# A change to a kernel

A Trainium2 kernel in raw Bass. Each change is traced through the code before it is run; then its result is given, and at the end why.

## The inputs

From the reference program:

~~~python
kernel_name = 'mk_recurrent_d4_jaxref_r8_35a37f'
~~~

The reference program's inputs, by name, type and shape:

~~~text
L0_attn_x: float32 [8, 512, 128]
L0_attn_qkv_w: float32 [384, 128]
L0_attn_qkv_b: float32 [384]
L0_attn_kn_g: float32 [8]
L0_attn_kn_b: float32 [8]
L0_attn_vn_g: float32 [8]
L0_attn_vn_b: float32 [8]
L0_attn_temperature: float32 [16, 1, 1]
L0_attn_attn_bias: float32 [16, 8, 8]
L0_attn_p1_w: float32 [128, 128]
L0_attn_p1_b: float32 [128]
L0_attn_p2_w: float32 [128, 128]
L0_attn_p2_b: float32 [128]
L0_ffn_gate_w: float32 [128, 8]
L0_ffn_gate_b: float32 [8]
L0_ffn_sh_w1: float32 [128, 512]
L0_ffn_sh_b1: float32 [512]
L0_ffn_sh_w2: float32 [512, 128]
L0_ffn_sh_b2: float32 [128]
L0_ffn_ew1: float32 [8, 128, 512]
L0_ffn_eb1: float32 [8, 512]
L0_ffn_ew2: float32 [8, 512, 128]
L0_ffn_eb2: float32 [8, 128]
L1_attn_W_in: float32 [128, 256]
L1_attn_b_in: float32 [256]
L1_attn_A: float32 [128]
L1_attn_C: float32 [128]
L1_attn_W_out: float32 [128, 128]
L1_attn_b_out: float32 [128]
L1_ffn_wr: float32 [128, 8]
L1_ffn_br: float32 [8]
L1_ffn_w1: float32 [8, 128, 512]
L1_ffn_b1: float32 [8, 512]
L1_ffn_w2: float32 [8, 512, 128]
L1_ffn_b2: float32 [8, 128]
L2_attn_Wq: float32 [128, 1024]
L2_attn_Wk: float32 [128, 1024]
L2_attn_Wv: float32 [128, 1024]
L2_attn_Wo: float32 [1024, 128]
L2_attn_rel_emb: float32 [32, 16]
L2_ffn_gate_w: float32 [8, 128]
L2_ffn_gate_b: float32 [8]
L2_ffn_w0: float32 [8, 256, 128]
L2_ffn_b0: float32 [8, 256]
L2_ffn_w1: float32 [8, 256, 128]
L2_ffn_b1: float32 [8, 256]
L2_ffn_w2: float32 [8, 128, 256]
L2_ffn_b2: float32 [8, 128]
L3_attn_Wq: float32 [128, 128]
L3_attn_bq: float32 [128]
L3_attn_Wk: float32 [128, 128]
L3_attn_bk: float32 [128]
L3_attn_Wv: float32 [128, 128]
L3_attn_bv: float32 [128]
L3_attn_Wo: float32 [128, 128]
L3_attn_bo: float32 [128]
L3_ffn_w_gate: int32 [384, 128]
L3_ffn_w_up: int32 [384, 128]
L3_ffn_w_down: int32 [128, 384]
~~~

## The kernel

This version passes the check below. Parts that the changes do not touch are left out, as marked.

~~~python
from contextlib import ExitStack
import numpy as np
import concourse.bass as bass
from concourse import mybir
F32 = mybir.dt.float32
I32 = mybir.dt.int32
F32R = mybir.dt.float32r
BF16 = mybir.dt.bfloat16
ALU = mybir.AluOpType
ACT = mybir.ActivationFunctionType
AX = mybir.AxisListType
P = 128
SEQ = 512
TPS = SEQ // P
HEADS = 16
EPS = 1e-5
LOWEST = -1e30
# ... lines 18 to 20 left out
ROWS = 256
# ... lines 22 to 24 left out
ROW = P + 2
# ... lines 26 to 29 left out
    def __init__(self, sem, depth=0, per=1):
        self.sem, self.depth, self.per = sem, depth, per
# ... lines 32 to 35 left out
class Link:
    def __init__(self, eng, sem, base=0):
        self.eng, self.sem, self.base, self.n = eng, sem, base, 0
    def __call__(self, ins):
        self.n += 1
        ins.then_inc(self.sem, 1)
        self.eng.wait_ge(self.sem, self.base + self.n)
class Stage:
    def __init__(self, k, name, ctx):
        self.k, self.name, self.ctx = k, name, ctx
    def sem(self, n):
        sem = self.ctx.enter_context(self.k.nc.semaphore(f"{self.name}_{n}"))
        self.k.stale.append(sem)
        return sem
    def count(self, n, depth=0, per=1):
        return Count(self.sem(n), depth, per)
    def sb(self, n, shape, dt=F32):
        return self.ctx.enter_context(self.k.nc.sbuf_tensor(f"{self.name}_{n}", shape, dt))
# ... lines 54 to 81 left out
def setup_block(k, loads):
    nc = k.nc
    with ExitStack() as ctx:
        st = Stage(k, "setup", ctx)
# ... lines 86 to 94 left out
        def _(pool):
# ... lines 96 to 99 left out
            link(nc.gpsimd.affine_select(out=k.ident[:], in_=k.ident[:], compare_op=ALU.not_equal, fill=1.0,
                                         base=0, pattern=[[-1, P]], channel_multiplier=1))
            link(nc.gpsimd.memset(k.block_diag[:], 1.0))
            link(nc.gpsimd.affine_select(out=bd, in_=bd, compare_op=ALU.is_ge, fill=0.0, base=0,
                                         pattern=[[-8, HEADS + 2], [0, 8]], channel_multiplier=1))
            link(nc.gpsimd.affine_select(out=bd, in_=bd, compare_op=ALU.is_ge, fill=0.0, base=7,
                                         pattern=[[8, HEADS + 2], [0, 8]], channel_multiplier=-1))
            link(nc.gpsimd.memset(k.before[:], 1.0))
            link(nc.gpsimd.affine_select(out=k.before[:], in_=k.before[:], compare_op=ALU.is_ge, fill=0.0, base=-1,
                                         pattern=[[1, P]], channel_multiplier=-1))
# ... lines 110 to 132 left out
        st = Stage(k, name, ctx)
# ... lines 134 to 160 left out
        st = Stage(k, name, ctx)
# ... lines 162 to 191 left out
def gather(k, sp, b, top, dst):
    rows = k.answers[k.n_sorted * k.LAYER_ROWS - 2 * k.NT * P:k.n_sorted * k.LAYER_ROWS, :].rearrange("(t p j) d -> p t j d", p=P, j=2)
    sp.dma_start(dst, rows[:, b * TPS:(b + 1) * TPS, 0:top, :]).then_inc(k.got[b], 16)
    k.n_got[b] += 16
def norm_block(k, name, combine, router=None, logits=None, keep=None, top=0, stage=None, bias=None):
    nc, NB = k.nc, k.NB
    RING = 4
    HALF = NB // 2
    with ExitStack() as ctx:
        st = Stage(k, name, ctx)
# ... lines 202 to 208 left out
        rows = st.sb("rows", [P, RING, TPS, 2, P]) if top == 2 else None
        xg = st.sb("xg", [P, RING, TPS, P]) if keep is None else None
        E = router.shape[1] if router is not None else 0
        turn_ps, logit_ps, flip_ps = k.banks[0:4], k.banks[4], k.banks[5:8]
# ... lines 213 to 352 left out
def route_block(k, name, logits, bias, top, kind, rows, layer, table=None):
    nc, T, E = k.nc, k.NT, EXPERTS
    n_tiles, most = slot_tiles(T * P, top), T * P // ROWS
    with ExitStack() as ctx:
        st = Stage(k, name, ctx)
# ... lines 358 to 389 left out
        def _(dve):
# ... lines 391 to 399 left out
            link(V.tensor_tensor(logits[:], logits[:], bias[:].unsqueeze(1).to_broadcast([P, T, E]), ALU.add))
# ... lines 401 to 409 left out
            rev_b = rev[:, :].unsqueeze(1).to_broadcast([P, T, E])
            for j in range(top):
# ... lines 412 to 415 left out
                if j == 0:
                    link(V.tensor_copy(rows[:, :, P + 1], tie[:]))
# ... lines 418 to 443 left out
            link(V.tensor_tensor(more[:], count.unsqueeze(2).to_broadcast([P, E, most]),
                                 steps[:].unsqueeze(1).to_broadcast([P, E, most]), ALU.is_gt))
# ... lines 446 to 451 left out
            link(V.scalar_tensor_tensor(place[:], first[:].unsqueeze(2).to_broadcast([P, E, T]), float(ROWS), place[:],
# ... lines 453 to 457 left out
            link(V.tensor_tensor(past[:], tile_no[:].unsqueeze(2).to_broadcast([P, n_tiles, E]),
                                 end[:].unsqueeze(1).to_broadcast([P, n_tiles, E]), ALU.is_ge))
# ... lines 460 to 463 left out
        def rank(pe):
            pe.wait_ge(counted, 1)
            nc.tensor.matmul(within[:, 0:E * T], k.before[:], flat(chosen), start=True, stop=True).then_inc(ranked, 1)
# ... lines 467 to 500 left out
def sorted_experts_block(k, name, top, chunks, func, packed, layer, gated=False):
# ... lines 502 to 507 left out
    width, most = packed.shape[2], k.most
    DEEP, ROW_DEEP, AT_DEEP, AHEAD = 4, 6, 8, 2
    with ExitStack() as ctx:
        st = Stage(k, name, ctx)
# ... lines 512 to 523 left out
        hidden, down, read = st.sem("hidden"), st.sem("down"), st.sem("read")
# ... lines 525 to 529 left out
        def _(sp):
            def load_rows(i):
# ... lines 532 to 534 left out
                rows = k.slots[i * ROWS:(i + 1) * ROWS, :].rearrange("(h p) d -> p h d", p=P)
                sp.dma_start(xs[:, i % ROW_DEEP], rows).then_inc(x_in[i % ROW_DEEP], 16)
# ... lines 537 to 552 left out
        def _(pool):
# ... lines 554 to 559 left out
            nc.gpsimd.iota(own[:], pattern=[[ROWS, most], [P, HALVES]], base=layer * k.LAYER_ROWS, channel_multiplier=1,
# ... lines 561 to 567 left out
        def _(pe):
# ... lines 569 to 573 left out
            def up_chunk(n):
# ... lines 575 to 578 left out
                if n >= ring:
                    pe.wait_ge(hidden, n - ring + 1)
# ... lines 581 to 585 left out
            def down_chunk(n):
                i, c = n // chunks, n % chunks
                pe.wait_ge(hidden, n + 1)
# ... lines 589 to 591 left out
                for h in range(HALVES):
                    ins = nc.tensor.matmul(down_ps[i % 2][:, h * P:(h + 1) * P], hT[:, n % (2 * chunks), h * P:(h + 1) * P],
                                           w[:, i % DEEP, at:at + P], start=(c == 0 and h == 0), stop=(c == chunks - 1),
                                           skip_group_check=True)
# ... lines 596 to 607 left out
        def _(act):
            for n in range(LAST + 1):
# ... lines 610 to 613 left out
                if gated:
                    if n >= 2:
                        act.wait_ge(hidden, n - 1)
                    nc.scalar.activation(gate[:, n % 2, :], up_ps[n % ring * 2 + 1][:, 0:ROWS], ACT.Silu,
                                         bias=bias).then_inc(gated_s, 1)
                else:
                    if n >= 2 * chunks:
                        act.wait_ge(down, n - 2 * chunks + 1)
                    nc.scalar.activation(hT[:, n % (2 * chunks), :], up_ps[n % ring][:, 0:ROWS], func, bias=bias).then_inc(hidden, 1)
        @block.vector
        def _(dve):
# ... lines 625 to 629 left out
            def answer(i):
# ... lines 631 to 634 left out
                nc.vector.tensor_tensor(y[:, i % Y_DEEP], down_ps[i % 2][:, 0:ROWS].rearrange("p (h d) -> p h d", d=P),
                                        b2.unsqueeze(1).to_broadcast([P, HALVES, P]), ALU.add).then_inc(read, 1)
            def name_rows(i):
                dve.wait_ge(x_in[i % ROW_DEEP], 16 * (i // ROW_DEEP + 1))
                marks = xs[:, i % ROW_DEEP]
                nc.vector.scalar_tensor_tensor(named[:, i % AT_DEEP], marks[:, :, P + 1], k.host[:, i:i + 1], marks[:, :, P],
                                               ALU.not_equal, ALU.add).then_inc(named_s, 1)
# ... lines 642 to 651 left out
            for n in range(LAST + 1):
# ... lines 653 to 655 left out
                if gated:
# ... lines 657 to 660 left out
                    nc.vector.scalar_tensor_tensor(hT[:, n % (2 * chunks), :], up_ps[n % ring * 2][:, 0:ROWS],
                                                   w[:, i % DEEP, b0:b0 + 1], gate[:, n % 2, :], ALU.add,
                                                   ALU.mult).then_inc(hidden, 1)
# ... lines 664 to 669 left out
def shared_block(k, name, chunks, func, w1, w2, b1, b2, xn, stage):
    nc, NB = k.nc, k.NB
    RING = 4
    LAST = NB * chunks - 1
    with ExitStack() as ctx:
        st = Stage(k, name, ctx)
        hT = st.sb("hT", [P, 2 * chunks, SEQ])
        rows = st.sb("rows", [P, RING, TPS, 2, P])
        based, dense, half_sum, summed = st.sem("based"), st.sem("dense"), st.sem("half_sum"), st.sem("summed")
        up, hidden, down = st.sem("up"), st.sem("hidden"), st.sem("down")
# ... lines 680 to 683 left out
        def _(sp):
            for b in range(NB):
                if b >= RING:
                    sp.wait_ge(summed, b - RING + 1)
                gather(k, sp, b, 2, rows[:, b % RING])
        @block.tensor
        def _(pe):
            def up_chunk(n):
# ... lines 692 to 694 left out
                if n >= 4:
                    pe.wait_ge(hidden, n - 3)
                nc.tensor.matmul(up_ps[n % 4][:], w1[:, c * P:(c + 1) * P], cols(k.xnT, b), start=True, stop=True).then_inc(up, 1)
            def down_chunk(n):
                b, c = n // chunks, n % chunks
                pe.wait_ge(hidden, n + 1)
                if c == 0 and b >= 2:
                    pe.wait_ge(dense, b - 1)
                for t in range(TPS):
                    ins = nc.tensor.matmul(down_ps[b % 2][:, t * P:(t + 1) * P], hT[:, n % (2 * chunks), t * P:(t + 1) * P],
                                           w2[:, c, :], start=(c == 0 and t == 0), stop=(c == chunks - 1), skip_group_check=True)
# ... lines 706 to 713 left out
        def _(act):
            for n in range(LAST + 1):
# ... lines 716 to 718 left out
                nc.scalar.activation(hT[:, n % (2 * chunks), :], up_ps[n % 4][:], func,
                                     bias=b1[:, n % chunks:n % chunks + 1]).then_inc(hidden, 1)
        @block.vector
        def _(dve):
            ready(k, dve, stage)
            for b in range(NB):
                nc.vector.tensor_tensor(tiles(k.g, b), tiles(xn, b), b2[:, :].unsqueeze(1).to_broadcast([P, TPS, P]),
                                        ALU.add).then_inc(based, 1)
            for b in range(NB):
# ... lines 728 to 732 left out
                for j in range(2):
# ... lines 734 to 737 left out
                    for t in range(TPS):
                        tile = b * TPS + t
                        g = k.g[:, tile, :]
                        ins = nc.vector.scalar_tensor_tensor(g, rows[:, b % RING, t, j, :], k.share[:, j, tile:tile + 1], g,
                                                             ALU.mult, ALU.add)
                    ins.then_inc(summed if j else half_sum, 1)
def quantized_ffn_block(k, name, chunks, turned):
    nc, NB = k.nc, k.NB
    N = NB * chunks
    with ExitStack() as ctx:
        st = Stage(k, name, ctx)
# ... lines 749 to 756 left out
        up, gated, hidden, down = st.sem("up"), st.sem("gated"), st.sem("hidden"), st.sem("down")
# ... lines 758 to 762 left out
        def _(pe):
            def up_chunk(n):
# ... lines 765 to 771 left out
                if n >= 2:
                    pe.wait_ge(hidden, n - 1)
# ... lines 774 to 779 left out
            def down_chunk(n):
                b, c = n // chunks, n % chunks
                pe.wait_ge(hidden, n + 1)
                if c == 0 and b >= 2:
                    pe.wait_ge(silu, b - 1)
                for t in range(TPS):
                    ins = nc.tensor.matmul(down_ps[b % 2][:, t * P:(t + 1) * P], hT[:, b % 2, c, t * P:(t + 1) * P],
                                           turned[:, 2, c, :], start=(c == 0 and t == 0), stop=(c == chunks - 1),
                                           skip_group_check=True)
# ... lines 789 to 796 left out
        def _(act):
# ... lines 798 to 810 left out
            for n in range(N):
                b, c = n // chunks, n % chunks
                act.wait_ge(up, n + 1)
                if n >= 2:
                    act.wait_ge(hidden, n - 1)
# ... lines 816 to 822 left out
        def _(dve):
# ... lines 824 to 849 left out
            for n in range(N):
# ... lines 851 to 854 left out
                V.tensor_tensor(hT[:, b % 2, c, :], up_ps[n % 2 * 2][:], gate[:, n % 2, :], ALU.mult).then_inc(hidden, 1)
# ... lines 856 to 870 left out
def build_kernel(nc, inputs, out):
# ... lines 872 to 875 left out
    k.NB = inputs["L0_attn_x"].shape[0]
    k.NT = k.NB * TPS
    with ExitStack() as ctx:
        sb = lambda n, s, dt=F32: ctx.enter_context(nc.sbuf_tensor(n, s, dt))
# ... lines 880 to 886 left out
        k.before, k.ones = sb("before", [P, P], BF16), sb("ones", [P, P], BF16)
# ... lines 888 to 891 left out
        k.slots = nc.dram_tensor("slots", (most * ROWS, ROW), F32, kind="Internal").ap()
        k.answers = nc.dram_tensor("answers", (3 * k.LAYER_ROWS, P), F32, kind="Internal").ap()
# ... lines 894 to 900 left out
        bank = lambda j: ctx.enter_context(nc.psum_tensor(f"bank{j}", [P, SEQ], F32))
        first = [bank(j) for j in range(2)]
        k.pairs = [ctx.enter_context(nc.psum_tensor(f"pair{j}", [P, 2, SEQ], F32)) for j in range(2)]
        k.banks = first + [pair[:, j, :] for pair in k.pairs for j in range(2)] + [bank(j) for j in range(6, 8)]
        k.stale, k.sb = [], sb
        k.w = {1: weights1(k, sb), 3: weights3(k, sb)}
        def run(n, layer):
            with ExitStack() as inner:
                layer(k, lambda name, shape, dt=F32: inner.enter_context(nc.sbuf_tensor(f"L{n}_{name}", shape, dt)))
            retire_block(k)
        run(0, layer0)
        with ExitStack() as middle:
            k.w[2] = weights2(k, lambda name, shape, dt=F32: middle.enter_context(nc.sbuf_tensor(name, shape, dt)))
# ... lines 914 to 916 left out
def project_block(k, name, channel, token):
    nc, NB = k.nc, k.NB
    with ExitStack() as ctx:
        st = Stage(k, name, ctx)
# ... lines 921 to 923 left out
        width = token[0].shape[1]
# ... lines 925 to 966 left out
        def _(dve):
            tok_out.credit(dve)
            with dve.Fori(0, NB) as b:
                for j in range(n_tb):
                    dve.wait_ge(tok_mm.sem, tok_mm.at(b * n_tb + j))
                    nc.vector.tensor_tensor(
                        token[2][:, bass.ds(b * TPS + j * per_bank, per_bank), :],
                        tok_ps[j][:].rearrange("p (t w) -> p t w", w=width),
                        token[1].unsqueeze(1).to_broadcast([P, per_bank, width]), ALU.add).then_inc(tok_out.sem, 1)
def linear_attention_block(k, qT, kv, c, beside=None):
    nc, NB = k.nc, k.NB
    W, NG = 2 * P, TPS * 2 * HEADS
    with ExitStack() as ctx:
        st = Stage(k, "lin", ctx)
# ... lines 981 to 994 left out
        over = lambda v: v.unsqueeze(2).to_broadcast([P, NG, 8])
        rows = lambda v: v.unsqueeze(1).to_broadcast([P, TPS, W])
# ... lines 997 to 1004 left out
        def _(dve):
# ... lines 1006 to 1016 left out
            def scale(link, b, par):
# ... lines 1018 to 1020 left out
                link(V.tensor_tensor(cen[:, par], cen[:, par], rows(c["gamma"]), ALU.mult))
                V.tensor_tensor(cen[:, par], cen[:, par], rows(c["beta"]), ALU.add).then_inc(normed.sem, 1)
# ... lines 1023 to 1031 left out
            def finish(link, b, par):
# ... lines 1033 to 1035 left out
                V.tensor_tensor(s, s, c["p2_b"].unsqueeze(1).to_broadcast([P, TPS, P]), ALU.add).then_inc(stored.sem, 1)
# ... lines 1037 to 1043 left out
        def _(act):
# ... lines 1045 to 1050 left out
            def hidden(b, par):
# ... lines 1052 to 1054 left out
            per_pair(act, (square, take_root, hidden))
# ... lines 1056 to 1100 left out
def layer0(k, sb):
    nc, i = k.nc, k.i
    W = 2 * P
    rows = sb("rows", [P, k.NT, ROW])
    xn = rows[:, :, 0:P]
# ... lines 1106 to 1109 left out
    with ExitStack() as ctx:
        def tmp(name, shape, dt=F32):
            return ctx.enter_context(nc.sbuf_tensor(f"L0t_{name}", shape, dt))
# ... lines 1113 to 1132 left out
        def work(dve, link):
# ... lines 1134 to 1136 left out
            link(V.tensor_tensor(heads(bias[:]), heads(k.block_diag[:, 0:P]), ab[:].unsqueeze(1).to_broadcast([P, HEADS, 8]), ALU.mult))
            for j, dst in enumerate((gamma[:, 0:P], gamma[:, P:W], beta[:, 0:P], beta[:, P:W])):
                link(V.tensor_copy(heads(dst), gb[:, j, :].unsqueeze(1).to_broadcast([P, HEADS, 8])))
# ... lines 1140 to 1143 left out
        route_block(k, "L0route", k.logits, gate_b, 2, "softmax", rows, 0)
        project_block(k, "L0proj", [(wT[:, 0:P], bq[:], 1.0, qT)], (wT[:, P:3 * P], bkv[:], kv))
        linear_attention_block(k, qT, kv, dict(gamma=gamma[:], beta=beta[:], temp=temp[:], bias=bias[:], xn=xn,
                                               p1=wT[:, 3 * P:4 * P], p2=wT[:, 4 * P:5 * P], p1_b=p1_b[:], p2_b=p2_b[:]),
                               beside_mixer(k, rows, 2, [(4, expert_loads(k, 0, packed, raw)), (5, shared), (1, k.w[1]["loads"])], rest=True))
# ... lines 1149 to 1151 left out
def state_space_block(k, c, beside=None):
    nc, NB = k.nc, k.NB
    with ExitStack() as ctx:
        st = Stage(k, "ssm", ctx)
# ... lines 1156 to 1191 left out
        def _(dve):
# ... lines 1193 to 1195 left out
            with dve.Fori(0, NB // 2) as g:
                for par in range(2):
                    b = g * 2 + par
                    dve.wait_ge(ev.sem, ev.at(b * 2 + 1))
                    nc.vector.tensor_tensor_scan(h[:, par, :], c["decay"].to_broadcast([P, SEQ]), vg[:, par, 0, :], 0.0,
# ... lines 1201 to 1205 left out
                for par in range(2):
                    b = g * 2 + par
                    dve.wait_ge(outm.sem, outm.at(b))
                    nc.vector.tensor_tensor(tiles(k.s, b), out_ps[par][:].rearrange("p (t d) -> p t d", d=P),
                                            c["b_out"].unsqueeze(1).to_broadcast([P, TPS, P]), ALU.add).then_inc(stored.sem, 1)
# ... lines 1211 to 1232 left out
def layer1(k, sb):
# ... lines 1234 to 1236 left out
    with ExitStack() as ctx:
        rows = ctx.enter_context(nc.sbuf_tensor("L1t_rows", [P, k.NT, ROW], F32))
        norm_block(k, "L1norm", True, w["wr"], k.logits, rows[:, :, 0:P])
        route_block(k, "L1route", k.logits, w["br"], 1, "argmax", rows, 1)
        state_space_block(k, w, beside_mixer(k, rows, 1, [(6, expert_loads(k, 1, packed, raw)), (2, k.w[2]["loads"])]))
    turn_block(k, "L1pack", 6, [(packed[:, :, 8 * P:8 * P + 4], [raw[:]])])
    sorted_experts_block(k, "L1moe", 1, 4, ACT.Gelu, packed, 1)
BUCKETS, MAX_DISTANCE = 32, 128
# ... lines 1245 to 1247 left out
def bucket_ranges():
    rel = np.arange(-(SEQ - 1), SEQ)
    n = -rel
    half = BUCKETS // 2
    exact = half // 2
    upper = (n < 0).astype(np.int32) * half
    n = np.abs(n)
    ratio = np.log(np.maximum(n, 1).astype(np.float32) / np.float32(exact)) / np.float32(np.log(MAX_DISTANCE / exact))
    large = np.minimum(exact + (ratio * np.float32(half - exact)).astype(np.int32), half - 1)
# ... lines 1257 to 1259 left out
class Bias:
    EARLY = 8
    def __init__(self, k, ctx, rel_T, skewed):
        st = Stage(k, "bias", ctx)
# ... lines 1264 to 1272 left out
        self.flipped, self.moved = st.sem("flipped"), st.sem("moved")
        self.slopes_set, self.slope_made, self.slope_summed = (st.sem(n) for n in ("slopes_set", "slope_made", "slope_summed"))
        self.rows_filled, self.steady_stored = st.sem("rows_filled"), st.sem("steady_stored")
    def lay_out(self, dve):
        V = self.k.nc.vector
        for bucket, a, e in self.ranges:
            V.tensor_copy(self.spread[:, a:e], self.rel_T[:, bucket:bucket + 1].to_broadcast([HEADS, e - a])).then_inc(self.filled, 1)
# ... lines 1280 to 1285 left out
    def make(self, pool):
        G, steady = self.k.nc.gpsimd, self.steady
# ... lines 1288 to 1292 left out
        G.affine_select(out=self.slope[:], in_=self.slope[:], compare_op=ALU.is_equal, fill=0.0, base=0,
                        pattern=[[0, 2], [-1, HEADS]], channel_multiplier=1).then_inc(self.slope_made, 1)
        link = Link(pool, self.flip_made)
        link(G.memset(self.flip[:], 0.0))
        link(G.affine_select(out=self.flip[:], in_=self.flip[:], compare_op=ALU.not_equal, fill=1.0,
                             base=1 - P, pattern=[[1, P]], channel_multiplier=1))
        for j in range(2):
            G.iota(steady[j][:, j:4:2, :], pattern=[[0, 2], [1, SEQ]], base=0, channel_multiplier=0,
# ... lines 1301 to 1304 left out
    def fill_rows(self, act):
        act.wait_ge(self.slope_summed, 2)
        for j in range(2):
            for row, col in ((1 - j, 2 * j), (3 - j, 2 * j + 1)):
                self.k.nc.scalar.copy(self.steady[j][:, row, :], self.column[:, col:col + 1].to_broadcast([HEADS, SEQ])).then_inc(self.rows_filled, 1)
# ... lines 1310 to 1323 left out
    def turn(self, pe, n, bank, before):
        if n == 0:
            pe.wait_ge(self.flip_made, 2)
        if before is not None:
            pe.wait_ge(self.moved, before)
        pe.wait_ge(self.read[n // 2], 16)
        self.k.nc.tensor.matmul(bank[:, 0:self.HALF], self.flip[:], self.place(n), start=True, stop=True).then_inc(self.flipped, 1)
    def move(self, act, n, bank):
        act.wait_ge(self.flipped, n + 1)
        self.k.nc.scalar.copy(self.place(n), bank[:, 0:self.HALF]).then_inc(self.moved, 1)
def t5_attention_block(k, wq, wk, wv, wo, skewed, loads, late_loads):
    nc, NB = k.nc, k.NB
    PAIRS, HALF, RING = HEADS // 2, P // 2, 4
    STEPS = NB * PAIRS
    with ExitStack() as ctx:
        st = Stage(k, "t5", ctx)
# ... lines 1340 to 1353 left out
        scored, biased, expd, turned = st.sem("scored"), st.sem("biased"), st.sem("expd"), st.sem("turned")
        moved = [st.sem("moved0"), st.sem("moved1")]
        mixed, inverted, widened = st.sem("mixed"), st.sem("inverted"), st.sem("widened")
# ... lines 1357 to 1362 left out
        rows = [slice(h * HALF, (h + 1) * HALF) for h in range(2)]
# ... lines 1364 to 1368 left out
        def _(pe):
# ... lines 1370 to 1392 left out
            def scores(n, t):
# ... lines 1394 to 1401 left out
                for j, (left, right) in enumerate(((q_hi, k_hi), (q_hi, k_lo), (q_lo, k_hi))):
                    for h in range(2):
                        ins = nc.tensor.matmul(score_ps[h][:], left[rows[h], n % 2, tile], right[rows[h], n % 2, :],
# ... lines 1405 to 1407 left out
            def turns(n, t):
                for h in range(2):
                    u = unit(n, t, h)
                    pe.wait_ge(expd, u + 1)
# ... lines 1412 to 1414 left out
            def mix(n, half):
                if half == 0:
                    pe.wait_ge(moved[0], (n + 1) * TPS)
                    pe.wait_ge(moved[1], (n + 1) * TPS)
                    pe.wait_ge(v_ready, n + 1)
                    if n >= 1:
                        pe.wait_ge(normed, n)
                for j in (2 * half, 2 * half + 1):
                    for h in range(2):
                        ins = nc.tensor.matmul(mix_ps[rows[h], :], v[:, n % 2, j, rows[h]], pT[n % 2][:, h, j, :],
                                               start=(j == 0), stop=(j == TPS - 1))
                if half == 1:
                    ins.then_inc(mixed, 1)
# ... lines 1428 to 1449 left out
            for n in range(STEPS + 2):
# ... lines 1451 to 1460 left out
                if 1 <= n <= STEPS:
                    mix(n - 1, 0)
# ... lines 1463 to 1467 left out
                if 1 <= n <= STEPS:
                    mix(n - 1, 1)
# ... lines 1470 to 1481 left out
        def _(act):
# ... lines 1483 to 1490 left out
            def store_v(n):
                act.wait_ge(v_made, n + 1)
                if n >= 2:
                    act.wait_ge(mixed, n - 1)
                nc.scalar.copy(v[:, n % 2], qv_ps[:].rearrange("p (t d) -> p t d", d=P)).then_inc(v_ready, 1)
            def exponents(n, t, h):
# ... lines 1497 to 1500 left out
                nc.scalar.activation(p[:, u % RING, :], p[:, u % RING, :], ACT.Exp, bias=low[:, u % 16:u % 16 + 1], scale=-1.0,
                                     accum_out=sums[:, n % 2, t * 2 + h:t * 2 + h + 1]).then_inc(expd, 1)
            def move(n, t):
                u = unit(n, t, 1)
                act.wait_ge(turned, u + 1)
                if n >= 2:
                    act.wait_ge(mixed, n - 1)
# ... lines 1508 to 1536 left out
        def _(dve):
# ... lines 1538 to 1566 left out
            def move(n, t):
                u = unit(n, t, 0)
                dve.wait_ge(turned, u + 1)
                if n >= 2:
                    dve.wait_ge(mixed, n - 1)
                nc.vector.tensor_copy(pT[n % 2][:, 0, :, t * P:(t + 1) * P],
                                      turn_ps[0][:].rearrange("p (j n) -> p j n", n=P)).then_inc(moved[0], 1)
            def invert(n):
                dve.wait_ge(expd, (n + 1) * 8)
# ... lines 1576 to 1578 left out
            def norm(n):
                dve.wait_ge(mixed, n + 1)
# ... lines 1581 to 1629 left out
        def _(pool):
            for n in range(STEPS):
# ... lines 1632 to 1634 left out
                nc.gpsimd.tensor_copy(wide[:], inverse[:, n % 2, :].unsqueeze(2).to_broadcast([P, 8, HALF])).then_inc(widened, 1)
# ... lines 1636 to 1652 left out
def layer2(k, sb):
    nc, i, w = k.nc, k.i, k.w[2]
    E, H = i["L2_ffn_w0"].shape[0], i["L2_ffn_w0"].shape[1]
# ... lines 1656 to 1662 left out
    with ExitStack() as ctx:
# ... lines 1664 to 1677 left out
        at, n_ints = 3 * H, k.w[3]["ints"].shape[2]
# ... lines 1679 to 1682 left out
        jobs += [(k.w[3]["w_n"][:].rearrange("p j d -> p (j d)"), [k.w[3]["w_n"][:, j, :] for j in range(4)], 0)]
        jobs += [(flts[:, j].rearrange("p c d -> p (c d)"), [flts[:, j, c, :] for c in range(n_ints)], 2) for j in range(3)]
        def work(dve, link):
            link(nc.vector.tensor_scalar(k.w[3]["bq"], k.w[3]["bq"], HEAD_SCALE, None, ALU.mult))
            link(nc.vector.tensor_scalar(flts, k.w[3]["ints"][:], DEQUANT, None, ALU.mult))
        weights_block(k, "L2w", [(packed[:, :, at + 2 * C:at + 2 * C + P], b2.partition_broadcast(P))], jobs, (3, 7), work)
    sorted_experts_block(k, "L2moe", 2, C, None, packed, 2, gated=True)
# ... lines 1690 to 1696 stand in the diff
    ROUNDS = range(-2, NB + 1)
    number, jobs = {}, 0
    for n in ROUNDS:
        for j, name in ODD_JOBS.items():
            if 0 <= n + AHEAD[name] < NB:
                number[n, j] = jobs
                jobs += 1
    with ExitStack() as ctx:
        st = Stage(k, "alibi", ctx)
        q_aug, k_aug = st.sb("q_aug", [P, AUG, GROUPS, SEQ], F32R), st.sb("k_aug", [P, AUG, GROUPS, SEQ], F32R)
        v_aug = st.sb("v_aug", [P, 2, TPS, HEADS, 32])
        p = st.sb("p", [P, P_RING, 2, SEQ])
# ... lines 1709 to 1729 stand in the diff
        def rows(r):
            return slice(32 * r, 32 * r + 32)
        def score_tick(n, j):
            return (n + 1, j + OFF) if j + OFF < TICKS else (n + 2, j + OFF - TICKS)
        def score_index(b, m):
            return b * S_JOBS + (m // 6) * 11 + min(m % 6, 4) * 2 + (m % 6 == 5) * (1 + (m // 6 in (0, 2)))
        def regions(quad):
            return ([(0, 0, SEQ)], [(1, 0, 3 * P), (3, 3 * P, SEQ)], [(2, 0, 2 * P)])[quad]
        @block.tensor
        def _(pe):
            def flips(n, j):
                u = n * TICKS + j
                G, quad, half = j // 6, j % 6 // 2, j % 2
                if j == 0:
                    pe.wait_ge(top_in[n % 2], 64 * (n // 2 + 1))
                if u >= 2:
# ... lines 1746 to 1764 stand in the diff
                    pe.wait_ge(maxed, s - 1)
                return score_ps[s % 2]
            def scores_one(b, s, G, r, t):
                bank = score_bank(s)
                w = (t + 1) * P
                nc.tensor.matmul(bank[:, 0:w], q_aug[rows(r), b % AUG, G, t * P:w], k_aug[rows(r), b % AUG, G, 0:w],
                                 start=True, stop=True).then_inc(scored, 1)
            def scores_second(b, s, G, r):
                bank = score_bank(s)
                for g in range(2):
                    ins = nc.tensor.matmul(bank[:, g * 2 * P:(g + 1) * 2 * P], q_aug[rows(r), b % AUG, G + g, P:2 * P],
                                           k_aug[rows(r), b % AUG, G + g, 0:2 * P], start=True, stop=True)
                ins.then_inc(scored, 1)
            def scores_first(b, s, r):
                bank = score_bank(s)
                if b == 0:
                    pe.wait_ge(hide_laid, 1)
                nc.tensor.matmul(bank[:].rearrange("p (g n) -> p g n", n=P), hide[:],
                                 k.before[:].unsqueeze(1).to_broadcast([P, GROUPS, P]), start=True, stop=True)
                for g in range(GROUPS):
                    ins = nc.tensor.matmul(bank[:, g * P:(g + 1) * P], q_aug[rows(r), b % AUG, g, 0:P],
                                           k_aug[rows(r), b % AUG, g, 0:P], start=False, stop=True,
                                           skip_group_check=True)
                ins.then_inc(scored, 1)
            def scores(b, m):
# ... lines 1790 to 1794 left out
                    scores_one(b, s, G, other, t)
                    scores_one(b, s + 1, G, other + 1, t)
                else:
                    scores_second(b, s, G // 2 * 2, other + G % 2)
                    if kind == 4 and G in (0, 2):
                        scores_first(b, s + 1, other + (G == 0))
                    if kind == 5 and G in (1, 3):
# ... lines 1802 to 1808 stand in the diff
                    pe.wait_ge(copied, n * GROUPS + G)
                for c, a, e in regions(part):
                    for r in range(4):
                        slot = (n * TICKS + 2 * quad + r // 2) % P_RING
                        ins = nc.tensor.matmul(mix_ps[rows(r), c * P:SEQ], v_aug[:, n % 2, c, 4 * G + r, :],
                                               p[:, slot, r % 2, a:e], start=(c == 0), stop=True, skip_group_check=True)
                ins.then_inc(mixed, 1)
# ... lines 1816 to 1837 left out
                    pe.wait_ge(top_split, b + 1)
                    ins = turn(nc, ps, [split[:, t].rearrange("p x h -> p (x h)") for t in range(TPS)], k.ident)
                ins.then_inc(odd_made, 1)
            for n in ROUNDS:
                for j in range(TICKS):
                    if 0 <= n < NB:
                        flips(n, j)
# ... lines 1845 to 1856 stand in the diff
        def _(act):
            def exponents(n, j):
                u = n * TICKS + j
                w = 2 * P if j % 6 // 2 == 2 else SEQ
                act.wait_ge(flipped, u + 1)
                if u >= P_RING:
                    act.wait_ge(mixed, (u - P_RING) // 2 + 1)
                nc.scalar.activation(p[:, u % P_RING, :, 0:w], flip_ps[u % 2][:, :, 0:w], ACT.Exp).then_inc(expd, 1)
            def copy_mixed(n, G):
                act.wait_ge(mixed, n * 12 + 3 * G + 3)
                if n >= 2:
                    act.wait_ge(odd_made, number[n - 1, 12] + 1)
                nc.scalar.copy(mixed_T[:, n % 2, G, :], mix_ps[:]).then_inc(copied, 1)
# ... lines 1870 to 1881 left out
            def store_v(n):
                b = n + 1
                act.wait_ge(odd_made, number[n, 4] + 1)
                if b >= 2:
                    act.wait_ge(mixed, 12 * (b - 1))
# ... lines 1887 to 1889 left out
            for n in ROUNDS:
                for j in range(TICKS):
                    if 0 <= n < NB:
                        exponents(n, j)
                    if j == 1 and 0 <= n + 2 < NB:
                        full_q(n)
                    if j == 3 and 0 <= n + 2 < NB:
# ... lines 1897 to 1906 stand in the diff
                    if j == 18 and 0 <= n + 1 < NB:
                        act.wait_ge(odd_made, number[n, 17] + 1)
                        if n + 1 >= 1:
                            act.wait_ge(top_stored, 16 * (n + 1))
                        nc.scalar.copy(top_T[:], odd_ps[0:2 * HEADS, :]).then_inc(odd_taken, 1)
        @block.vector
        def _(dve):
# ... lines 1914 to 1918 left out
            def tops_second(b, s, G, r):
                dve.wait_ge(scored, s + 1)
                for g in range(2):
                    h, half = 4 * (G + g) + r, slice(g * 2 * P, (g + 1) * 2 * P)
                    ins = nc.vector.tensor_tensor_reduce(out=junk[:, s % 2, half], in0=score_ps[s % 2][:, half],
# ... lines 1924 to 1958 left out
            def norm(n, j):
# ... lines 1960 to 1964 left out
                nc.vector.tensor_tensor(att[:, t, :].rearrange("p (h c) -> p h c", c=W), turned[:, :, 0:W],
                                        inverse[:, t % 2, :].unsqueeze(2).to_broadcast([P, HEADS, W]), ALU.mult).then_inc(odd_taken, 1)
            def add_bias(n):
                dve.wait_ge(odd_made, number[n, 19] + 1)
                nc.vector.tensor_tensor(tiles(k.s, n - 1), odd_ps[:].rearrange("p (t d) -> p t d", d=P),
                                        bo.unsqueeze(1).to_broadcast([P, TPS, P]), ALU.add).then_inc(odd_taken, 1)
            nc.vector.tensor_scalar(hide[:], k.ident[:], LOWEST, None, ALU.mult).then_inc(hide_laid, 1)
            nc.vector.memset(later[:, 0:SEQ - P], 0.0).then_inc(later_laid, 1)
            nc.vector.tensor_scalar(later[:, SEQ - P:SEQ], k.before[:], LOWEST, None, ALU.mult).then_inc(later_laid, 1)
            dve.wait_ge(later_laid, 2)
            for n in ROUNDS:
                for j in range(TICKS):
                    b, m = score_tick(n, j)
                    if 0 <= b < NB:
                        tops(b, m)
                        if m == TICKS - 1:
# ... lines 1981 to 1987 left out
                    if j == 20 and 0 <= n - 1 < NB:
                        add_bias(n)
        @block.gpsimd
        def _(pool):
            def low_part(b, side, cut, low):
                pool.wait_ge(cut, b + 1)
# ... lines 1994 to 2015 stand in the diff
                        low_part(n + 2, 1, k_cut, k_low)
        @block.sync
        def _(sp):
            def store(b, side, low):
                sp.wait_ge(low, b + 1)
                if b >= 2:
# ... lines 2022 to 2024 left out
            def load(b, side):
                sp.wait_ge(stored[side], 48 * (b + 1))
                if b >= AUG:
                    sp.wait_ge(flipped, TICKS * (b - AUG + 1))
                dst = (q_aug, k_aug)[side][:, b % AUG].bitcast(F32)
                sp.dma_start(dst, k.aug_dram[side][b % 2].rearrange("(g r) w n -> (r w) g n", r=4)).then_inc(aug_in[b % 2], 16)
            def load_top(b):
# ... lines 2032 to 2037 left out
                for r in range(4):
                    dst = q_aug[32 * r + 28:32 * r + 30, b % AUG].bitcast(F32)
# ... lines 2040 to 2049 left out
def weights3(k, sb):
    i = k.i
    C = i["L3_ffn_w_gate"].shape[0] // P
# ... lines 2053 to 2061 left out
def layer3(k, sb):
    nc, i, w = k.nc, k.i, k.w[3]
    C = i["L3_ffn_w_gate"].shape[0] // P
# ... lines 2065 to 2069 left out
def kernel(**inputs):
# ... lines 2071 to 2076 left out
    for name, value in inputs.items():
        a = _np.ascontiguousarray(value)
        arrays[f"in_{name}_dram"] = a
        aps[name] = nc.dram_tensor(f"in_{name}_dram", a.shape, _mybir.dt.from_np(a.dtype), kind="ExternalInput").ap()
    shape = inputs["L0_attn_x"].shape
    out = nc.dram_tensor("out_0_dram", shape, _mybir.dt.float32, kind="ExternalOutput").ap()
# ... lines 2083 to 2085 left out
~~~

## The check

Each version is built for the chip and then run in the instruction-level simulator with its race detector on. The run must end, and the outputs must be finite and agree with the reference within bounds. A version can fail by a data race, a semaphore race, a deadlock, NaN or inf, wrong values, a read of memory that it has not written, or a refusal by the build. The simulator fills memory that was never written with NaN and refuses most reads of bytes that still belong to an earlier tile. The race detector takes semaphore waits and drains, with what follows from them, as order. Queue order serves between TensorE's matmuls and transposes, except in the row-tile case below; on another engine it does not order a compute instruction's write after an earlier compute instruction's read, whatever the distance. It also counts as data races, when nothing orders them, two engines on one PSUM bank and 32-partition quadrant, reads included; two matmuls from different row tiles of one tiling mode into one bank and quadrant; and two Pool instructions in which different Q7 cores both read or both write the same 16 partitions, the cores being counted from each operand's start partition. A wait on an engine's compute instruction covers its earlier compute instructions. Most reads of SBUF or PSUM bytes last written under another tensor's name are refused, padding included.

## Change 1, to the kernel above

~~~diff
--- before.py
+++ after.py
@@ -1690,7 +1690,7 @@
 def alibi_attention_block(k, wT, bq, bk, bv, bo, scale):
     nc, NB = k.nc, k.NB
     GROUPS, W, TICKS, OFF, S_JOBS = 4, P // HEADS, 24, 8, 44
-    P_RING, AUG = 6, 3
+    P_RING, AUG = 8, 3
     Q_HI, Q_LO, POS = 0, 2, 3
     ODD_JOBS = {0: "q", 2: "k", 4: "v", 6: "turn", 8: "turn", 10: "turn", 12: "turn", 14: "att", 17: "max", 19: "out"}
     AHEAD = {"q": 2, "k": 2, "v": 1, "turn": -1, "att": -1, "out": -1, "max": 1}
@@ -1709,21 +1709,19 @@
         full, hi, lo = (st.sb(n, [P, 2, SEQ]) for n in ("full", "hi", "lo"))
         later, junk = st.sb("later", [P, SEQ]), st.sb("junk", [P, 2, SEQ], BF16)
         hide = st.sb("hide", [P, P], BF16)
-        one, veil = st.sb("one", [P, 4, P], BF16), st.sb("veil", [P, 4, P], BF16)
         top, split = st.sb("top", [P, TPS, HEADS]), st.sb("split", [P, TPS, 2, HEADS])
         top_T = st.sb("top_T", [2 * HEADS, SEQ])
         inverse, att, att_T = st.sb("inverse", [P, 2, HEADS]), st.sb("att", [P, TPS, P]), st.sb("att_T", [P, SEQ])
         mixed_T = k.g[:].rearrange("p t d -> p (t d)").rearrange("p (e g n) -> p e g n", e=2, g=GROUPS)
         top_dram = nc.dram_tensor("aug_top", (2, 2, HEADS, SEQ), F32, kind="Internal").ap()
         ones_cleared, ones_laid, hide_laid, later_laid = (st.sem(n) for n in ("ones_cleared", "ones_laid", "hide_laid", "later_laid"))
-        cleared, veiled = st.sem("cleared"), st.sem("veiled")
         odd_made, odd_taken = st.sem("odd_made"), st.sem("odd_taken")
         q_cut, q_low, k_cut, k_low = (st.sem(n) for n in ("q_cut", "q_low", "k_cut", "k_low"))
         stored = [st.sem(f"stored{j}") for j in range(2)]
         aug_in = [st.sem(f"aug_in{j}") for j in range(2)]
         top_stored, top_in = st.sem("top_stored"), [st.sem(f"top_in{j}") for j in range(2)]
         scored, maxed, top_cut, top_split = (st.sem(n) for n in ("scored", "maxed", "top_cut", "top_split"))
-        flipped, expd, mixed = st.sem("flipped"), st.sem("expd"), st.sem("mixed")
+        flipped, expd, hidden, mixed = st.sem("flipped"), st.sem("expd"), st.sem("hidden"), st.sem("mixed")
         copied, inverted = st.sem("copied"), st.sem("inverted")
         score_ps, flip_ps, mix_ps, odd_ps = k.banks[0:2], k.pairs, k.banks[6], k.banks[7]
         block = ctx.enter_context(nc.Block())
@@ -1746,19 +1744,9 @@
                     pe.wait_ge(expd, u - 1)
                 for c, a, e in regions(quad):
                     for r in (2 * half, 2 * half + 1):
-                        nc.tensor.matmul(flip_ps[u % 2][:, r % 2, a:e], k_aug[rows(r), n % AUG, G, c * P:(c + 1) * P],
-                                         q_aug[rows(r), n % AUG, G, c * P:SEQ], start=(a == 0), stop=True, skip_group_check=True)
-            def veils(n, j):
-                u = n * TICKS + j
-                quad, half = j % 6 // 2, j % 2
-                if u == 0:
-                    pe.wait_ge(veiled, 8)
-                for part in range(4):
-                    w = 32 * (part + 1)
-                    for c, a, e in regions(quad):
-                        for r in (2 * half, 2 * half + 1):
-                            ins = nc.tensor.matmul(flip_ps[u % 2][:, r % 2, a:a + w], one[rows(r), part, :], veil[rows(r), part, 0:w],
-                                                   start=False, stop=True, skip_group_check=True)
+                        ins = nc.tensor.matmul(flip_ps[u % 2][:, r % 2, a:e], k_aug[rows(r), n % AUG, G, c * P:(c + 1) * P],
+                                               q_aug[rows(r), n % AUG, G, c * P:SEQ], start=(a == 0), stop=True,
+                                               skip_group_check=True)
                 ins.then_inc(flipped, 1)
             def score_bank(s):
                 if s >= 2:
@@ -1802,7 +1790,7 @@
                         scores_first(b, s + 1, other + (G == 3))
             def mix(n, quad):
                 G, part = quad // 3, quad % 3
-                pe.wait_ge(expd, n * TICKS + 2 * quad + 2)
+                pe.wait_ge(hidden, n * TICKS + 2 * quad + 2)
                 if quad == 0:
                     pe.wait_ge(odd_taken, number[n - 1, 4] + 1)
                 if part == 0 and n * GROUPS + G >= 1:
@@ -1845,12 +1833,10 @@
                     b, m = score_tick(n, j)
                     if 0 <= b < NB:
                         scores(b, m)
-                    if 0 <= n < NB:
-                        veils(n, j)
-                    if j % 2 == 1 and j >= 3 and 0 <= n < NB:
-                        mix(n, (j - 3) // 2)
-                    if j == 1 and 0 <= n - 1 < NB:
-                        mix(n - 1, TICKS // 2 - 1)
+                    if j % 2 == 0 and j >= 4 and 0 <= n < NB:
+                        mix(n, (j - 4) // 2)
+                    if j in (0, 2) and 0 <= n - 1 < NB:
+                        mix(n - 1, TICKS // 2 - 2 + j // 2)
                     if (n, j) in number:
                         odd_job(n, j, ODD_JOBS[j])
         @block.scalar
@@ -1897,10 +1883,10 @@
                         full_k(n)
                     if j == 5 and 0 <= n + 1 < NB:
                         store_v(n)
-                    if j == 2 and 0 <= n - 1 < NB:
+                    if j == 3 and 0 <= n - 1 < NB:
                         copy_mixed(n - 1, 3)
-                    if j in (8, 14, 20) and 0 <= n < NB:
-                        copy_mixed(n, (j - 8) // 6)
+                    if j in (9, 15, 21) and 0 <= n < NB:
+                        copy_mixed(n, (j - 9) // 6)
                     if j == 15 and 0 <= n - 1 < NB:
                         act.wait_ge(odd_made, number[n, 14] + 1)
                         nc.scalar.activation(att_T[:], odd_ps[:], ACT.Identity, bias=bv, scale=1.0).then_inc(odd_taken, 1)
@@ -1994,22 +1980,24 @@
                 if b >= 1:
                     pool.wait_ge(stored[side], 48 * b)
                 nc.gpsimd.tensor_tensor(lo[:, side, :], full[:, side, :], hi[:, side, :], ALU.subtract).then_inc(low, 1)
+            def hide_later(n, j):
+                u = n * TICKS + j
+                w = SEQ if j % 6 // 2 == 1 else P
+                pool.wait_ge(expd, u + 1)
+                for a in range(0, w, 3 * P):
+                    corner = p[:, u % P_RING, :, a:a + P]
+                    ins = nc.gpsimd.affine_select(out=corner, in_=corner, compare_op=ALU.is_ge, fill=0.0, base=0,
+                                                  pattern=[[0, 2], [1, P]], channel_multiplier=-1)
+                ins.then_inc(hidden, 1)
             low_part(0, 0, q_cut, q_low)
             low_part(0, 1, k_cut, k_low)
             nc.gpsimd.memset(v_aug[:], 0.0).then_inc(ones_cleared, 1)
             pool.wait_ge(ones_cleared, 1)
             nc.gpsimd.memset(v_aug[:].rearrange("p e t h c -> p (e t h) c")[:, :, W:W + 1], 1.0).then_inc(ones_laid, 1)
-            nc.gpsimd.memset(one[:], 0.0).then_inc(cleared, 1)
-            nc.gpsimd.memset(veil[:], 0.0).then_inc(cleared, 1)
-            pool.wait_ge(cleared, 2)
-            for r in range(4):
-                nc.gpsimd.affine_select(out=one[rows(r)], in_=one[rows(r)], compare_op=ALU.not_equal, fill=1.0, base=0,
-                                        pattern=[[-32, 4], [1, P]], channel_multiplier=-1).then_inc(veiled, 1)
-                nc.gpsimd.affine_select(out=veil[rows(r)], in_=veil[rows(r)], compare_op=ALU.is_ge, fill=LOWEST, base=0,
-                                        pattern=[[-32, 4], [1, P]], channel_multiplier=-1).then_inc(veiled, 1)
-            pool.wait_ge(veiled, 8)
             for n in ROUNDS:
                 for j in range(TICKS):
+                    if 0 <= n < NB:
+                        hide_later(n, j)
                     if j == 2 and 1 <= n + 2 < NB:
                         low_part(n + 2, 0, q_cut, q_low)
                     if j == 4 and 1 <= n + 2 < NB:
~~~

### Trace

1. The diff, in order.
- `P_RING` goes from 6 to 8, so `p` is `[P, 8, 2, SEQ]`; `AUG` stays 3.
- The buffers `one` and `veil` go.
- The semaphores `cleared` and `veiled` go, and `hidden` is added.
- In `flips`, the increment of `flipped` moves from the removed `veils` to the last flip matmul (banks in `k.pairs`).
- `mix` waits on `hidden` in place of `expd`.
- The PE schedule issues `mix` at even ticks from 4, with the last two at ticks 0 and 2 of the next round.
- On Act, `copy_mixed` moves from ticks 2, 8, 14, 20 to 3, 9, 15, 21.
- On Pool, `hide_later` with `affine_select` is added, the preparation of `one` and `veil` is removed, and the tick loop calls `hide_later` before `low_part`.

2. Space. `p` grows by 2*2*512*4 = 8192 bytes per partition. The two bf16 buffers gave back 2*4*128*2 = 2048, so the growth is 6144. Most allocations alive in this block are left out (weights, `k.g`, `k.s`), so no total can be formed. This remains an open risk.

3. Does `flipped` still cover all the matmuls of a tick? `ins` is reassigned in the loop and `ins.then_inc(flipped, 1)` stands after it. For quad 1 the matmuls are (c=1, r), (c=1, r+1), (c=3, r), (c=3, r+1), and the last one increments. Matmuls complete in program order, so one increment per tick covers the four. There are still 24 per round, so SP's `TICKS * (b - AUG + 1)` keeps its meaning.

4. Are the PSUM bits right without the veils? `start=(a == 0)` clears the bank at the first region. In quad 1 the region 3P:SEQ uses `start=False` on bits just cleared and overwrites, as the Trainium skill's page on PSUM states for clear bits. Row tiles: tick u uses pair u%2 = half, and r%2 picks the bank, so each bank sees only one r (r=0 and 1 on the first pair, 2 and 3 on the second). No two row tiles share a bank. Reuse of a pair waits `expd >= u - 1`, which is the exponent of u-2.

5. Is the mask placed rightly? A flip tile has keys on partitions and queries from c*P along the columns, so the diagonal corner of each region is its first P columns. Quad 0 has its corner at 0, quad 1 at 0 and 384, quad 2 at 0. `hide_later` has w = 512 for quad 1, and `range(0, 512, 384)` gives 0 and 384; otherwise w = 128 gives 0 only. The predicate is query index minus partition >= 0, which keeps query >= key and fills 0.0 elsewhere. Pattern `[[0, 2], [1, P]]` fits the corner's `[P, 2, P]`. The operand is fp32 in SBUF, which Pool may access. Sums appear to come from the ones column in `v_aug`, written by the `W:W + 1` memset, so they see the zeroed values too.

6. Could the unmasked exponent give inf? Future keys in a corner are now exponentiated without -1e30. The maxima in `tops` are taken with `later` and `hide` in play, so a future key can exceed the subtracted maximum. If the position term were signed with a slope near 0.7, 127 positions give about 90, just above fp32 exp's limit near 88.7. Some of the lines that build the position rows are left out, as are the slopes. Whatever the value is, `affine_select` replaces it by a fill rather than multiplying, so no NaN should form, and `mix` reads only after `hidden`. Inf in an intermediate corner is possible; it is not consumed.

7. Order on a slot of `p`. Act writes slot u%8 and increments `expd`. Pool waits `expd >= u + 1`, rewrites the corners and increments `hidden` on the last of them; a wait on that covers the earlier one. PE waits `hidden >= n*24 + 2*quad + 2`: quad 0 of n=0 needs 2, that is u=0 and 1; quad 11 needs 24. Act's write of the columns outside the corners reaches PE through Pool's own wait. Reuse at u=8 waits `mixed >= 1`, which is mix 0 reading slots 0 and 1, and u=9 waits 1 also. A middle case is u=30: `(22)//2 + 1 = 12`, mix 11 of n=0 read u=22 and 23, slots 6 and 7, and 30%8 = 6. Mixed implies hidden for that slot, so Pool is done as well.

8. Is every quad mixed once? Ticks 4 to 22 give 0 to 9, and the next round's ticks 0 and 2 give 12-2+0 = 10 and 11. Round NB exists in `ROUNDS`, so n-1 = NB-1 is finished there. Order stays ascending, so `mixed` counts agree with `n * 12 + 3 * G + 3`.

9. Deadlock between PE and Act? `copy_mixed(n, 0)` at Act tick 9 needs mix 2, issued at PE tick 8. Mix 3 at PE tick 10 needs `copied >= 4n + 1`, which Act gives after exponent 9, whose flips came at PE tick 9. The others follow: mix 5 at 14 and copy at 15, mix 8 at 20 and copy at 21, mix 11 at tick 2 and copy at 3, then mix 0 at 4. The `n >= 2` wait on `number[n - 1, 12]` lies a round back. `store_v` at Act tick 5 needs `12 * (b - 1)`, complete by PE tick 2. Flips at u need exponent u-2, which needs mix (u-10)//2, issued no later than tick u-6. No cycle.

10. Can Pool block the ring through `low_part`? At tick 2 Pool has finished unit 2, then waits `q_cut` and `stored`. PE needs unit 3 hidden only at mix 1, tick 6; after the tick 4 `low_part`, unit 5 is needed at tick 8. `full_q` runs on Act at tick 1 and `full_k` at 3, so the inputs precede. The cut's exact tick and the SP loop's order are left out; the stores of b-1 appear to depend on nothing later than earlier rounds.

11. What went with `veiled`? PE's wait for 8 at u=0 also covered Pool's ones memset of `v_aug`. Now PE's first `hidden` wait covers it, since that memset precedes every `hide_later` on Pool. Any uses of `one`, `veil` or `cleared` in printed lines are gone. Pool neighbours all start at partition 0, so the same Q7 core serves the same partitions; the two corners of quad 1 are disjoint, and `lo` is another buffer.

12. Weighing: masks, counts and schedule are consistent. The riskiest new access is Pool rewriting a slot of `p` between Act and PE, closed by `pool.wait_ge(expd, u + 1)` and `pe.wait_ge(hidden, n * TICKS + 2 * quad + 2)`. What remains is the 6144 bytes of growth and a transient inf in a corner that is replaced before use. The forecast is that it passes.

Verdict before the run: it passes the check (chance of passing: 80 in 100).

### Result

The version produced NaN or inf.

~~~text
NonfiniteError: dt.float32@pair0_set:[[1024, 128], [1, 1024]]_acted has 10 nonfinite elements, 0.00762939453125%
~~~

## Why change 1 failed

Another version passed the same check. Against the failing version (the hunks that bear on the fault; 4 others are left out):

~~~diff
--- before.py
+++ after.py
@@ -1744,9 +1744,17 @@
                     pe.wait_ge(expd, u - 1)
                 for c, a, e in regions(quad):
                     for r in (2 * half, 2 * half + 1):
-                        ins = nc.tensor.matmul(flip_ps[u % 2][:, r % 2, a:e], k_aug[rows(r), n % AUG, G, c * P:(c + 1) * P],
-                                               q_aug[rows(r), n % AUG, G, c * P:SEQ], start=(a == 0), stop=True,
-                                               skip_group_check=True)
+                        nc.tensor.matmul(flip_ps[u % 2][:, r % 2, a:e], k_aug[rows(r), n % AUG, G, c * P:(c + 1) * P],
+                                         q_aug[rows(r), n % AUG, G, c * P:SEQ], start=(a == 0), stop=True, skip_group_check=True)
+            def veil(n, j):
+                u, quad = n * TICKS + j, j % 6 // 2
+                if u == 0:
+                    pe.wait_ge(hide_laid, 1)
+                for half in range(2):
+                    bank = flip_ps[u % 2][:, half, :].rearrange("p (c n) -> p c n", n=P)
+                    corners = bank[:, 0:TPS:3, :] if quad == 1 else bank[:, 0:1, :]
+                    ins = nc.tensor.matmul(corners, k.before[:], hide[:].unsqueeze(1).to_broadcast([P, corners.shape[1], P]),
+                                           start=False, stop=True, skip_group_check=True)
                 ins.then_inc(flipped, 1)
             def score_bank(s):
                 if s >= 2:
@@ -1833,10 +1841,12 @@
                     b, m = score_tick(n, j)
                     if 0 <= b < NB:
                         scores(b, m)
-                    if j % 2 == 0 and j >= 4 and 0 <= n < NB:
-                        mix(n, (j - 4) // 2)
-                    if j in (0, 2) and 0 <= n - 1 < NB:
-                        mix(n - 1, TICKS // 2 - 2 + j // 2)
+                    if 0 <= n < NB:
+                        veil(n, j)
+                    if j % 2 == 1 and j >= 3 and 0 <= n < NB:
+                        mix(n, (j - 3) // 2)
+                    if j == 1 and 0 <= n - 1 < NB:
+                        mix(n - 1, TICKS // 2 - 1)
                     if (n, j) in number:
                         odd_job(n, j, ODD_JOBS[j])
         @block.scalar
@@ -1980,15 +1990,6 @@
                 if b >= 1:
                     pool.wait_ge(stored[side], 48 * b)
                 nc.gpsimd.tensor_tensor(lo[:, side, :], full[:, side, :], hi[:, side, :], ALU.subtract).then_inc(low, 1)
-            def hide_later(n, j):
-                u = n * TICKS + j
-                w = SEQ if j % 6 // 2 == 1 else P
-                pool.wait_ge(expd, u + 1)
-                for a in range(0, w, 3 * P):
-                    corner = p[:, u % P_RING, :, a:a + P]
-                    ins = nc.gpsimd.affine_select(out=corner, in_=corner, compare_op=ALU.is_ge, fill=0.0, base=0,
-                                                  pattern=[[0, 2], [1, P]], channel_multiplier=-1)
-                ins.then_inc(hidden, 1)
             low_part(0, 0, q_cut, q_low)
             low_part(0, 1, k_cut, k_low)
             nc.gpsimd.memset(v_aug[:], 0.0).then_inc(ones_cleared, 1)
@@ -1996,8 +1997,6 @@
             nc.gpsimd.memset(v_aug[:].rearrange("p e t h c -> p (e t h) c")[:, :, W:W + 1], 1.0).then_inc(ones_laid, 1)
             for n in ROUNDS:
                 for j in range(TICKS):
-                    if 0 <= n < NB:
-                        hide_later(n, j)
                     if j == 2 and 1 <= n + 2 < NB:
                         low_part(n + 2, 0, q_cut, q_low)
                     if j == 4 and 1 <= n + 2 < NB:
~~~

The rule comes from the check and its message: an infinity in an activation's result already fails.

In the kernel before the change, `veils` added `LOWEST` to every future-key score in a diagonal corner of `flip_ps` before `flipped` was raised. The change raises `flipped` on the last raw flip matmul. Act then runs `ACT.Exp` on unmasked corners, and `hide_later` zeroes them only after `expd`.

The subtracted maximum excludes future keys, so their exponents can be positive, and fp32 exp overflows near 88.7. The message names a 128 by 1024 view of `pair0` as activated: 10 of 131072 elements is 0.00762939453125%. A full-width call means quad 0 or 1. Likely the steep position slope drives this; its values are not printed.

The repair's `veil` matmul, with `k.before[:]` and `hide[:]`, adds `LOWEST` exactly where key exceeds query and then raises `flipped`. Its call before the exponent's wait is met cures the cause, and removing `hide_later` follows.

On a chip (not run), `affine_select` with `fill=0.0` replaces the corner before `mix` reads it, so likely only the checker objects.

The trace in hindsight. Step 6 went wrong. It computed the danger itself, "127 positions give about 90, just above fp32 exp's limit near 88.7", then closed it with "it is not consumed". That assumed the check looks only at values that reach a reader.

The check lists "NaN or inf" as a failure of its own beside "wrong values", and the message places it at an activated view of `pair0`, which `nc.scalar.activation(p[:, u % P_RING, :, 0:w], ...)` reads. The printed code showed the rest: `later` and `hide` keep future keys out of the maxima, and `ACT.Exp` now precedes the only mask. Sixteen heads under the name `alibi` make a steepest slope near 0.7 the natural expectation.

Step 12 carried the transient infinity as harmless and so ranked it below the order of accesses to `p`. The counts in steps 2, 7, 8 and 9 hold on recount. The open space risk of step 2 did not materialise: the build produced a program that ran. Whether the passing version keeps that growth is not shown, since its `P_RING` line is not in the printed hunks.

To carry over. When a causal mask moves from before an exponential to after it, bound the exponent of the masked entries against maxima that exclude them; an overflow there fails a finiteness check even if the entry is overwritten before any use.
